# A change to a kernel

A Trainium2 kernel in raw Bass. Each change is traced through the code before it is run; then its result is given, and at the end why.

## The inputs

From the reference program:

~~~python
kernel_name = 'mk_decoder_postln_d1_seqx_r4_2c579a'
~~~

The reference program's inputs, by name, type and shape:

~~~text
x: float32 [8, 512, 256]
ctx_1024: float32 [8, 1024, 256]
L0_attn_Wq: float32 [1024, 256]
L0_attn_Wk: float32 [1024, 256]
L0_attn_Wv: float32 [256, 256]
L0_attn_Wdl: float32 [192, 256]
L0_attn_Wdt: float32 [16, 256]
L0_attn_Wout: float32 [256, 256]
L0_attn_A_log: float32 [16]
L0_attn_dt_bias: float32 [16]
L0_attn_Lp: float32 [16, 12]
L0_attn_ln_g: float32 [256]
L0_attn_ln_b: float32 [256]
L0_xattn_Wq: float32 [256, 256]
L0_xattn_Wk: float32 [256, 256]
L0_xattn_Wv: float32 [256, 256]
L0_xattn_Wo: float32 [256, 256]
L0_xattn_bo: float32 [256]
L0_ffn_gate_w: float32 [32, 256]
L0_ffn_gate_b: float32 [32]
L0_ffn_w1: float32 [32, 257, 1024]
L0_ffn_w2: float32 [32, 1025, 256]
~~~

## The kernel

This version passes the check below. Parts that the changes do not touch are left out, as marked.

~~~python
from contextlib import ExitStack
import numpy as np
import concourse.bass as bass
from concourse import mybir
F32 = mybir.dt.float32
BF16 = mybir.dt.bfloat16
ALU = mybir.AluOpType
ACT = mybir.ActivationFunctionType
AX_X = mybir.AxisListType.X
P = 128
B, T, D = 8, 512, 256
H, S, HD = 16, 64, 16
LV = 12
KV = 1024
E, F = 32, 1024
G = T // P
KD = D // P
# ... lines 18 to 26 left out
NV = D + H * LV
# ... lines 28 to 61 left out
def prologue(nc, sh, dram):
    with ExitStack() as ctx:
        def sb(name, shape, dt=F32):
            return ctx.enter_context(nc.sbuf_tensor(name, shape, dt))
        def sem(name):
            return ctx.enter_context(nc.semaphore(name))
# ... lines 68 to 87 left out
        def _(sp):
# ... lines 89 to 101 left out
        def _(pool):
# ... lines 103 to 112 left out
        def _(pe):
# ... lines 114 to 129 left out
        def _(dve):
# ... lines 131 to 158 left out
        def _(act):
# ... lines 160 to 174 left out
class Lane:
# ... lines 176 to 179 left out
        self.per_batch = n["mid"]
# ... lines 181 to 187 left out
    def count(self, sec, b, name):
        return self.latest(sec, b, (name, 0))
# ... lines 190 to 204 left out
    return sec not in ("pro", "tail"), sec in ("mid", "last", "tail"), sec in ("first", "mid")
def sa_pair(sec, i, lag):
    now, prev, _ = flags(sec)
# ... lines 208 to 210 left out
    now, prev, nxt = flags(section)
# ... lines 212 to 235 left out
def self_attention(nc, sh, dram):
    with ExitStack() as ctx:
        def sb(name, shape, dt=F32):
            return ctx.enter_context(nc.sbuf_tensor(name, shape, dt))
        def sem(name):
            return ctx.enter_context(nc.semaphore(name))
        wq, wk = sb("wq", [P, KD, H * S]), sb("wk", [P, KD, H * S])
        wvl, wo = sb("wvl", [P, KD, NV]), sb("wo", [P, KD, D])
# ... lines 244 to 277 left out
        vl_loaded, w_loaded = sem("sa_vl_loaded"), sem("sa_w_loaded")
        x_loaded, xv_loaded, zeroed = sem("sa_x_loaded"), sem("sa_xv_loaded"), sem("sa_zeroed")
        act_full, act_evac = sem("sa_act_full"), sem("sa_act_evac")
# ... lines 281 to 285 left out
        y_ready, var, rstd_ready, n1_ready = sem("sa_y_ready"), sem("sa_var"), sem("sa_rstd"), sem("sa_n1_ready")
# ... lines 287 to 290 left out
        def _(sp):
# ... lines 292 to 310 left out
        def _(pe):
            def body(sec, b):
# ... lines 313 to 321 left out
                def evacuated_a(name):
                    pe.wait_ge(act_evac, SA_ACT.latest(sec, b, (name, ACT_SLOTS)))
# ... lines 324 to 427 left out
        def _(act):
            def body(sec, b):
                now, prev, nxt = flags(sec)
                bn = b + 1 if now else 0
                def full(name):
                    act.wait_ge(act_full, SA_ACT.count(sec, b, name))
                    return psA[:, SA_ACT.slot(sec, name)]
# ... lines 435 to 505 left out
        def _(pool):
# ... lines 507 to 612 left out
        def _(dve):
# ... lines 614 to 616 left out
            def body(sec, b):
                now, prev, nxt = flags(sec)
                bn = b + 1 if now else 0
                def full(name):
                    dve.wait_ge(dve_full, SA_DVE.count(sec, b, name))
                    return psV[:, SA_DVE.slot(sec, name)]
# ... lines 623 to 668 left out
                if sec == "pro":
                    dve.nop().then_inc(dve_evac, DVE_SLOTS)
                    spread_sums()
                    level_factors()
                    dve.wait_ge(w_loaded, 16 * 5)
                    dve.wait_ge(zeroed, 3)
                    return
                xb = sh.x[:, bass.ds((b - 1) * G, G), :] if prev else None
                for i in range(PAIRS):
# ... lines 678 to 719 left out
                    if i in (3, 4) and prev:
                        for g in (2 * i - 6, 2 * i - 5):
                            src = full(("out", g))
                            nc.vector.tensor_tensor(o[:, g, :], src[:, 0:D], xb[:, g, :], ALU.add).then_inc(dve_evac, 1)
                    if i == 4 and prev:
                        dve.drain()
                        layer_norm_stats(nc, dve, o, stats, mv).then_inc(var, 1)
# ... lines 727 to 732 left out
                    if i == 6 and prev:
                        nc.vector.tensor_tensor(o[:], n1[:], xb, ALU.add)
                        dve.drain()
                        layer_norm_stats(nc, dve, o, stats, mv).then_inc(var, 1)
# ... lines 737 to 752 left out
def load_group_weights(sp, sh, dram, which, n, e0):
    dst = sh.w1[n][:] if which == 1 else sh.w2[n][:]
    dst = dst.rearrange("p (e c) -> p e c", e=EG)
    for j in range(EG):
        e = bass.ds(e0 + j, 1)
        if which == 1:
            src = dram["w1"][e, 0:D, :].rearrange("o (p k) n -> p (o k n)", k=KD)
        else:
            src = dram["w2"][e, 0:F, :].rearrange("o (p c) n -> p (o c n)", c=FC)
        sp.dma_start(dst[:, j, :], src).then_inc((sh.w1_loaded if which == 1 else sh.w2_loaded)[n], 16)
# ... lines 763 to 773 stand in the diff
    a, v = [], []
    if section == "pro":
        a = ["x1T", "q", ("k", 0), ("k", 1), ("v", 0)]
        for pos in range(LEAD):
            m, n = max_step(pos)
            v += m + n
        return a, v
# ... lines 781 to 811 stand in the diff
def per_batch(sec, b, n, k):
    return b * n + k
def cross_attention(nc, sh, dram):
    with ExitStack() as ctx:
        def sb(name, shape, dt=F32):
            return ctx.enter_context(nc.sbuf_tensor(name, shape, dt))
        def sem(name):
            return ctx.enter_context(nc.semaphore(name))
        early, half, scores, values = Region(sh.w1[0]), Region(sh.w2[0]), Region(sh.w1[1]), Region(sh.w2[1])
        KP, QP = early.take(2, 3, KV, dt=BF16), early.take(2, 3, T, dt=BF16)
        R, cT, wq = early.take(KV), early.take(KD, KV), early.take(KD, D)
        Kst, Qst = zip(*((r.take(8, KV, dt=BF16), r.take(8, T, dt=BF16)) for r in (half, scores)))
        x1T, xs = half.take(KD, T), half.take(G, D)
# ... lines 825 to 827 left out
        wo, zero = sb("cwo", [P, KD, D]), sb("zero", [P, 1])
        gw = sb("gw", [P, KD, E])
        gb, bo = sb("gb", [E, 1]), sb("bo", [P, D])
        x2T, oT = sb("x2T", [P, KD, T]), sb("oT", [P, KD, T])
        mx = sb("mx", [P, 2, 16, 2])
        nm, nr = sb("nm", [P, 16]), sb("nr", [P, 16])
        NM = sb("NM", [P, 8, 16], BF16)
# ... lines 835 to 838 left out
        o2 = sb("o2", [P, G, D])
        stats, mv, rstd = sb("cstats", [P, G, 6]), sb("cmv", [P, G, 2]), sb("crstd", [P, G, 1])
        L, L2 = sb("L", [E, T]), sb("L2", [E, T])
        P8p, mgp = sb("P8", [P, T]), sb("mg", [P, D])
        P8, mg = P8p[0:E], mgp[0:E]
# ... lines 844 to 846 left out
        psV = ctx.enter_context(nc.psum_tensor("cpsV", [P, 3, BANK], F32))
        acc = ctx.enter_context(nc.psum_tensor("cacc", [P, BANK], F32))
        qk_loaded, w_loaded, ctx_loaded, zeroed = sem("ca_wqk"), sem("ca_w"), sem("ca_ctx"), sem("ca_zeroed")
# ... lines 850 to 859 stand in the diff
            eng.wait_ge(whole_ready, count)
            if n < 2:
                high, mid, low, r = KP[:, n, 0, :], KP[:, n, 1, :], KP[:, n, 2, :], R[:]
            else:
                high, mid, low = QP[:, :, 0, :], QP[:, :, 1, :], QP[:, :, 2, :]
                r = R[:].rearrange("p (h t) -> p h t", h=2)
            zeros = zero[:].broadcast_to([P, KV]) if n < 2 else zero[:].unsqueeze(2).broadcast_to([P, 2, T])
            ops.tensor_tensor(high, r, zeros, ALU.add)
            eng.drain()
            ops.tensor_tensor(r, r, high, ALU.subtract)
            eng.drain()
            ops.tensor_tensor(mid, r, zeros, ALU.add)
            eng.drain()
            ops.tensor_tensor(low, r, mid, ALU.subtract)
            eng.drain().then_inc(parts_ready, 1)
        ctx_b = lambda b: dram["ctxT"][:, bass.ds(b * KV, KV)].rearrange("(k p) t -> p k t", p=P)
        xb = lambda b: sh.x[:, bass.ds(b * G, G), :]
        @block.sync
        def _(sp):
            for dst, src in ((wq, "cWqT"), (wk, "cWkT")):
                sp.dma_start(dst[:], dram[src].rearrange("(k p) n -> p k n", p=P)).then_inc(qk_loaded, 16)
            sp.dma_start(cT[:], ctx_b(0)).then_inc(ctx_loaded, 16)
            for dst, src in ((wv, "cWvT"), (wo, "cWoT"), (gw, "gateT")):
# ... lines 883 to 893 stand in the diff
                             nmT[:]).then_inc(nm_stacked, 16)
# ... lines 895 to 927 stand in the diff
                        load_group_weights(sp, sh, dram, 1, 1, EG)
                        sp.wait_ge(av_done, B * STEPS)
                        load_group_weights(sp, sh, dram, 2, 1, EG)
# ... lines 931 to 933 left out
        def _(pe):
            def body(sec, b):
                now, prev, nxt = flags(sec)
                def take_a(name, after=None):
                    pe.wait_ge(act_evac, CA_ACT.latest(sec, b, (name, 0), (after, 2)))
# ... lines 939 to 942 left out
                def evacuated_a(name):
                    pe.wait_ge(act_evac, CA_ACT.count(sec, b, name) + 2)
                def transpose_x(name, src):
# ... lines 946 to 950 left out
                    last.then_inc(act_full, 1)
                def project_k(hk):
                    out = take_a(("k", hk))
                    for n in range(2):
                        for k in range(KD):
                            last = nc.tensor.matmul(out[:, n * BANK:(n + 1) * BANK], wk[:, k, hk * P:(hk + 1) * P],
                                                    cT[:, k, n * BANK:(n + 1) * BANK], start=(k == 0), stop=(k == KD - 1))
                    last.then_inc(act_full, 1)
                def project_q():
                    out = take_a("q", after="x1T")
                    for hk in range(2):
                        for k in range(KD):
                            last = nc.tensor.matmul(out[:, hk * T:(hk + 1) * T], wq[:, k, hk * P:(hk + 1) * P], x1T[:, k, :],
                                                    start=(k == 0), stop=(k == KD - 1))
                    last.then_inc(act_full, 1)
                def project_v(hv):
                    out = take_a(("v", hv))
                    for c in range(KT):
                        for k in range(KD):
                            last = nc.tensor.matmul(out[:, c * P:(c + 1) * P], cT[:, k, c * P:(c + 1) * P],
                                                    wv[:, k, hv * P:(hv + 1) * P], start=(k == 0), stop=(k == KD - 1))
# ... lines 972 to 979 stand in the diff
                        g, half = 2 * (pos % 2) + k // 2, k % 2
                        nc.tensor.matmul(out, Qst[q // 2][0:ROWS, hh, g * P:(g + 1) * P],
                                         Kst[q // 2][0:ROWS, hh, half * BANK:(half + 1) * BANK],
                                         start=True, stop=True).then_inc(dve_full, 1)
                def max_transpose(pos):
                    for name in max_step(pos)[1]:
                        done = (pos // KT - 1)
                        pe.wait_ge(nm_ready, b * QUADS + done + 1)
# ... lines 988 to 990 left out
                def values(bb, s):
                    q, c = s // KT, s % KT
                    if c == 0:
                        pe.wait_ge(acc_evac, bb * QUADS + q + 1)
                        if q == 0:
                            pe.wait_ge(act_evac, v0_evacuated(bb))
                        if q == 2:
                            evacuated_a(("v", 1))
                    for jj in range(4):
                        last = nc.tensor.matmul(acc[BLK * jj:BLK * (jj + 1), :], Vc[:, c, 4 * q + jj, :],
                                                Pr[:, (2 * s + jj // 2) % 4, (jj % 2) * T:(jj % 2 + 1) * T],
                                                start=(c == 0), stop=(c == KT - 1))
                    last.then_inc(av_done, 1)
# ... lines 1004 to 1010 left out
                def o_transposes(bb, q):
                    out = take_v(("otr", q))
                    pe.wait_ge(acc_evac, bb * QUADS + q + 2)
                    for g in range(G):
                        last = nc.tensor.transpose(out[:, g * P:(g + 1) * P], OT[:, g * P:(g + 1) * P], sh.ident[:])
                    last.then_inc(dve_full, 1)
                if sec == "pro":
# ... lines 1018 to 1020 left out
                    pe.wait_ge(ctx_loaded, 16)
                    project_k(0)
                    project_k(1)
                    pe.wait_ge(w_loaded, 16 * 5)
                    project_v(0)
                    pe.wait_ge(zeroed, 4)
                    for pos in range(LEAD):
                        max_scores(pos, 0, 1, 2, 3)
                        max_transpose(pos)
# ... lines 1030 to 1044 stand in the diff
                        for pp in range(2):
                            out = take_a(("s", s, pp))
                            for n in range(2):
                                hh = 4 * (q % 2) + 2 * pp + n
                                last = nc.tensor.matmul(out[:, n * T:(n + 1) * T],
# ... lines 1050 to 1115 stand in the diff
                        max_transpose(s + LEAD)
            sections(pe, body)
        @block.scalar
# ... lines 1119 to 1124 stand in the diff
                    act.wait_ge(act_full, CA_ACT.count(sec, b, name))
                    return psA[:, CA_ACT.slot(sec, name)]
                def to_rows(name, dst):
                    nc.scalar.copy(dst[:].rearrange("p k t -> p (k t)"), full(name)).then_inc(act_evac, 1)
# ... lines 1129 to 1135 stand in the diff
                    act.drain().then_inc(whole_ready, 1)
                def evac_k(hk):
                    evac_whole(hk, ("k", hk))
                def evac_q():
                    evac_whole(2, "q")
                def evac_v(hv):
                    src = full(("v", hv)).rearrange("p (c h d) -> p c h d", c=KT, d=HD)
                    nc.scalar.copy(Vc[:, :, 8 * hv:8 * hv + 8, 0:HD], src).then_inc(act_evac, 1)
                if sec == "pro":
# ... lines 1145 to 1147 left out
                    evac_k(1)
# ... lines 1149 to 1151 left out
                for s in range(STEPS if now else TAIL_STEPS):
                    if now:
                        for pp in range(2):
                            src = full(("s", s, pp))
                            if pp == 0 and (s >= 2 or prev):
# ... lines 1157 to 1182 stand in the diff
                        act.wait_ge(av_done, (bb * QUADS + q + 1) * KT)
                        nc.scalar.copy(OT[:], acc[:]).then_inc(acc_evac, 1)
            sections(act, body)
        @block.gpsimd
        def _(pool):
            for t in (Vc, NM, P8p, mgp):
                nc.gpsimd.memset(t[:], 0.0)
            pool.drain()
            nc.gpsimd.memset(Vc[:, :, :, HD:HD + 1], 1.0).then_inc(zeroed, 1)
            pool.drain()
            for k in Kst:
# ... lines 1194 to 1215 stand in the diff
            dve.nop().then_inc(dve_evac, 3)
            dve.nop().then_inc(p8_saved, 16)
            nc.vector.memset(zero[:], 0.0)
            dve.drain().then_inc(zeroed, 1)
            def body(sec, b):
                now, prev, nxt = flags(sec)
# ... lines 1222 to 1251 stand in the diff
                            dve.wait_ge(nm_stacked, g_done * 16)
                        nc.vector.tensor_copy(nmT[:], src[0:48, 0:P // 2].bitcast(BF16))
                        dve.drain().then_inc(nmt_ready, 1)
                        dve.nop().then_inc(dve_evac, 1)
                def outputs(q):
                    src = full(("otr", q)).rearrange("p (g j c) -> p g j c", g=G, c=BLK)
                    nc.vector.reciprocal(rec[:], src[:, :, :, HD])
                    dve.drain()
                    ov = O[:].rearrange("p g (h c) -> p g h c", c=HD)
                    for g in range(G):
                        last = nc.vector.tensor_tensor(ov[:, g, 4 * q:4 * q + 4], src[:, g, :, 0:HD],
                                                       rec[:, g].unsqueeze(2).broadcast_to([P, 4, HD]), ALU.mult)
                    dve.drain().then_inc(o_ready, 1)
                    dve.nop().then_inc(dve_evac, 1)
                if sec == "pro":
                    for count, n in enumerate((2, 0, 1)):
                        parts(dve, nc.vector, n, count + 1)
                    dve.wait_ge(w_loaded, 16 * 5)
# ... lines 1270 to 1301 stand in the diff
                            nc.vector.max(m8[:], L[:])
                            dve.drain()
# ... lines 1304 to 1329 stand in the diff
        def sb(name, shape, dt=F32):
            return ctx.enter_context(nc.sbuf_tensor(name, shape, dt))
        def sem(name):
            return ctx.enter_context(nc.semaphore(name))
# ... lines 1334 to 1343 left out
        b_loaded, b1_full, zeroed, mg_ready = sem("ex_b"), sem("ex_b1"), sem("ex_zeroed"), sem("ex_mg")
        h_full, h_evac, ht_full, z_ready, h_ready = (
            sem("ex_h_full"), sem("ex_h_evac"), sem("ex_ht_full"), sem("ex_z"), sem("ex_h_ready"))
        o_full, o_evac, o_saved = sem("ex_o_full"), sem("ex_o_evac"), sem("ex_o_saved")
        block = ctx.enter_context(nc.Block())
        @block.sync
        def _(sp):
# ... lines 1351 to 1361 left out
        def _(pool):
# ... lines 1363 to 1371 left out
        def _(pe):
            pe.nop().then_inc(h_full, 2)
            pe.nop().then_inc(o_full, 2)
# ... lines 1375 to 1407 left out
        def _(act):
            act.nop().then_inc(h_evac, 1)
            act.nop().then_inc(o_saved, 32)
            act.wait_ge(zeroed, 1)
            with act.Fori(0, GROUPS // 2) as it:
                for n in range(2):
                    act.wait_ge(h_full, it * 2 + n + 3)
                    nc.scalar.copy(hS[:], psH[:]).then_inc(h_evac, 1)
# ... lines 1416 to 1425 left out
        def _(dve):
            dve.nop().then_inc(z_ready, 1)
            dve.nop().then_inc(o_evac, 1)
# ... lines 1429 to 1431 left out
            with dve.Fori(0, GROUPS // 2) as it:
                for n in range(2):
                    dve.wait_ge(ht_full, it * 2 + n + 1)
                    nc.vector.tensor_tensor(
                        z[:], psT[:].rearrange("p c (j b) -> p c j b", b=BLK)[:, :, :, 0:B],
                        b1T[:, :, bass.ds(it * (2 * EG) + EG * n, EG)].unsqueeze(3).broadcast_to([P, FC, EG, B]),
                        ALU.add).then_inc(z_ready, 1)
def combine(nc, sh, dram, out):
    with ExitStack() as ctx:
        def sb(name, shape, dt=F32):
            return ctx.enter_context(nc.sbuf_tensor(name, shape, dt))
        def sem(name):
            return ctx.enter_context(nc.semaphore(name))
# ... lines 1445 to 1452 left out
        loaded, bias_added = [sem(f"co_loaded_{n}") for n in range(2)], sem("co_bias")
        full, summed, var, rstd_ready, y_ready = sem("co_full"), sem("co_summed"), sem("co_var"), sem("co_rstd"), sem("co_y")
        saved = [sem(f"co_saved_{n}") for n in range(2)]
        block = ctx.enter_context(nc.Block())
        @block.sync
        def _(sp):
            first = 2 * D
            sp.dma_start(oall[:, 0:2].rearrange("e b d -> e (b d)"), sh.o_dram[:, 0:first]).then_inc(loaded[0], 16)
            sp.dma_start(oall[:, 2:B].rearrange("e b d -> e (b d)"), sh.o_dram[:, first:]).then_inc(loaded[1], 16)
            with sp.Fori(0, B // 2 - 1) as it:
                for n in range(2):
                    sp.wait_ge(full, it * 2 + n + 1)
                    sp.dma_start(p8[n][:], sh.p8_dram[:, bass.ds(it * (2 * T) + (2 + n) * T, T)]).then_inc(sh.p8_loaded[n], 16)
        @block.tensor
        def _(pe):
            pe.nop().then_inc(summed, 2)
            def batch(b, n, count):
                pe.wait_ge(sh.p8_loaded[n], count * 16 + 16)
                pe.wait_ge(summed, count * 2 + n + 1)
# ... lines 1472 to 1475 left out
                last.then_inc(full, 1)
# ... lines 1477 to 1484 left out
        def _(dve):
# ... lines 1486 to 1490 left out
            with dve.Fori(0, B // 2) as it:
                for n in range(2):
                    dve.wait_ge(full, it * 2 + n + 1)
# ... lines 1494 to 1497 left out
                    layer_norm_stats(nc, dve, r[n], stats, mv[n]).then_inc(var, 1)
        @block.gpsimd
        def _(pool):
            with pool.Fori(0, B // 2) as it:
                for n in range(2):
                    pool.wait_ge(var, it * 2 + n + 1)
# ... lines 1504 to 1509 left out
                    nc.gpsimd.tensor_scalar(shift[n][:, :, 0], shift[n][:, :, 0], -1.0, None, ALU.mult
                                            ).then_inc(rstd_ready, 1)
        @block.scalar
        def _(act):
            act.nop().then_inc(y_ready, 2)
            for n in range(2):
                act.nop().then_inc(saved[n], 16)
            with act.Fori(0, B // 2) as it:
                for n in range(2):
                    act.wait_ge(rstd_ready, it * 2 + n + 1)
# ... lines 1520 to 1528 left out
def decoder_layer(nc, dram, out):
    sh = Shared()
    with ExitStack() as ctx:
        sh.x = ctx.enter_context(nc.sbuf_tensor("x_tok", [P, B * G, D], F32))
        sh.ident = ctx.enter_context(nc.sbuf_tensor("ident", [P, P], F32))
        sh.identb = ctx.enter_context(nc.sbuf_tensor("identb", [P, P], BF16))
        sh.mhalf = ctx.enter_context(nc.sbuf_tensor("mhalf", [P, 8], F32))
        sh.eps = ctx.enter_context(nc.sbuf_tensor("eps", [P, 8], F32))
        sh.mT = ctx.enter_context(nc.sbuf_tensor("mT", [P, KD, E, B], F32))
        sh.p8_dram = nc.dram_tensor("p8_scratch", (E, B * T), F32, kind="Internal").ap()
        sh.o_dram = nc.dram_tensor("o_scratch", (E, B * D), F32, kind="Internal").ap()
# ... lines 1540 to 1545 left out
        with ExitStack() as weights:
            sh.w1, sh.w2 = ([weights.enter_context(nc.sbuf_tensor(f"w{k}_{n}", [P, WCOLS], F32)) for n in range(2)]
# ... lines 1548 to 1552 left out
            sh.p8 = [weights.enter_context(nc.sbuf_tensor(f"p8_{n}", [E, T], F32)) for n in range(2)]
            sh.b2_loaded = weights.enter_context(nc.semaphore("b2_loaded"))
            sh.p8_loaded = [weights.enter_context(nc.semaphore(f"p8_loaded_{n}")) for n in range(2)]
# ... lines 1556 to 1562 stand in the diff
    a = {n: np.asarray(v) for n, v in inputs.items()}
    t = lambda n: np.ascontiguousarray(a[n].T)
    feature_major = lambda v: np.ascontiguousarray(v.transpose(2, 0, 1)).reshape(D, -1)
    arrays = {
# ... lines 1567 to 1570 left out
        "Lp": a["L0_attn_Lp"].reshape(1, -1), "ln_g": a["L0_attn_ln_g"][None], "ln_b": a["L0_attn_ln_b"][None],
        "dt_bias": np.ascontiguousarray(np.tile(a["L0_attn_dt_bias"], B)[:, None]),
        "A_log": np.ascontiguousarray(np.tile(a["L0_attn_A_log"], B)[:, None]),
# ... lines 1574 to 1579 left out
    dram = {n: nc.dram_tensor("in_" + n, v.shape, mybir.dt.from_np(v.dtype), kind="ExternalInput").ap()
# ... lines 1581 to 1585 left out
~~~

## The check

Each version is built for the chip and then run in the instruction-level simulator with its race detector on. The run must end, and the outputs must be finite and agree with the reference within bounds. A version can fail by a data race, a semaphore race, a deadlock, NaN or inf, wrong values, a read of memory that it has not written, or a refusal by the build. The simulator fills memory that was never written with NaN and refuses most reads of bytes that still belong to an earlier tile.

## Change 1, to the kernel above

~~~diff
--- before.py
+++ after.py
@@ -763,11 +763,15 @@
 QUADS, KT = 4, KV // P
 STEPS = QUADS * KT
 LEAD = 12
-TAIL_STEPS = 20
+TAIL_STEPS = 18
 CA_SCALE = HD ** -0.5
 ROWS = 6 * HD
-Q_PARTS = (0, 0, 1, 0, 2, 1)
-K_PARTS = (0, 1, 0, 2, 0, 1)
+Q_PARTS = (0, 0, 0, 1, 1, 2)
+K_PARTS = (0, 1, 2, 0, 1, 0)
+STACKED = 16 * 2 * len(Q_PARTS)
+OUTPUTS, X1T, PROJECT_V1, PROJECT_Q, MERGE, PROJECT_O, NORM = 1, 0, 1, 2, 3, 5, 7
+PROJECT_K, X2T, COPY_X2, GATE, GATE_EXP, TOP8, TOP8_T, PICK, PICK_T = (7, 11), 9, 10, 11, 13, 14, 15, 16, 17
+PROJECT_V0 = 17
 def max_step(pos):
     return [("m", pos, k) for k in range(4)], ([("nmT", pos // KT - 1)] if pos % KT == 0 and pos else [])
 def ca_jobs(section):
@@ -781,31 +785,25 @@
     now, prev, nxt = section != "tail", section != "first", section in ("first", "mid")
     for s in range(STEPS if now else TAIL_STEPS):
         if now:
-            m, n = max_step(s + LEAD)
-            if nxt or s + LEAD < STEPS:
-                v += m[:2]
             a += [("s", s, 0), ("s", s, 1)]
-            if s == 2:
-                a.append(("v", 1))
+            a += [("v", 1)] * (s == PROJECT_V1)
         if prev:
-            if s == 2:
-                v.append(("otr", 3))
-            if s == 4:
-                a.append("oT")
-            if s in (6, 7):
-                v += [("wo", 2 * (s - 6)), ("wo", 2 * (s - 6) + 1)]
-            if s == 12:
-                a.append("x2T")
-            v += {13: ["lg"], 17: ["p8T"], 18: ["mg"], 19: ["mT"]}.get(s, [])
-        if now and s % KT == 2 and s > KT:
-            v.append(("otr", s // KT - 1))
+            a += {MERGE: ["oT"], X2T: ["x2T"]}.get(s, [])
         if nxt:
-            a += {5: ["x1T"], 7: [("k", 0)], 10: [("k", 1)], 13: ["q"], 20: [("v", 0)]}.get(s, [])
-        if now:
-            if nxt or s + LEAD < STEPS:
-                v += m[2:]
-            if nxt or s + LEAD <= STEPS:
-                v += n
+            a += {X1T: ["x1T"], PROJECT_Q: ["q"], PROJECT_V0: [("v", 0)]}.get(s, [])
+            a += [("k", hk) for hk in range(2) if s == PROJECT_K[hk]]
+        m, n = max_step(s + LEAD)
+        if now and (nxt or s + LEAD < STEPS):
+            v += m[0:2]
+        if s % KT == OUTPUTS and (now and s > KT or prev and s < KT):
+            v.append(("otr", (s // KT - 1) % QUADS))
+        if prev:
+            v += [("wo", g) for g in range(G) if s == PROJECT_O]
+            v += {GATE: ["lg"], TOP8_T: ["p8T"], PICK: ["mg"], PICK_T: ["mT"]}.get(s, [])
+        if now and (nxt or s + LEAD < STEPS):
+            v += m[2:4]
+        if now and (nxt or s + LEAD <= STEPS):
+            v += n
     return a, v
 CA_ACT = Lane({s: ca_jobs(s)[0] for s in SECTIONS}, 2)
 CA_DVE = Lane({s: ca_jobs(s)[1] for s in SECTIONS}, 3)
@@ -850,10 +848,11 @@
         act_full, act_evac = sem("ca_act_full"), sem("ca_act_evac")
         dve_full, dve_evac = sem("ca_dve_full"), sem("ca_dve_evac")
         whole_ready, parts_ready = sem("ca_whole_ready"), sem("ca_parts_ready")
-        stacked, nm_ready, nmt_ready, nm_stacked = (
-            sem("ca_stacked"), sem("ca_nm_ready"), sem("ca_nmt_ready"), sem("ca_nm_stacked"))
+        stacked = [sem(f"ca_stacked_{q}") for q in range(QUADS)]
+        nm_ready, nmt_ready, nm_stacked = sem("ca_nm_ready"), sem("ca_nmt_ready"), sem("ca_nm_stacked")
         av_done, acc_evac, o_ready = sem("ca_av_done"), sem("ca_acc_evac"), sem("ca_o_ready")
-        var, rstd_ready, x2_ready, xs_ready = sem("ca_var"), sem("ca_rstd"), sem("ca_x2"), sem("ca_xs")
+        var, rstd_ready = sem("ca_var"), sem("ca_rstd")
+        bo_added, x2_ready, x2_copied, xs_ready = sem("ca_bo_added"), sem("ca_x2"), sem("ca_x2_copied"), sem("ca_xs")
         l_ready, e_ready, p8_ready, p8_saved = sem("ca_l"), sem("ca_e"), sem("ca_p8"), sem("ca_p8_saved")
         block = ctx.enter_context(nc.Block())
         def parts(eng, ops, n, count):
@@ -883,11 +882,15 @@
                 sp.dma_start(dst[:], dram[src].rearrange("(k p) n -> p k n", p=P)).then_inc(w_loaded, 16)
             sp.dma_start(bo[:], dram["bo"].broadcast_to([P, D])).then_inc(w_loaded, 16)
             sp.dma_start(gb[:], dram["gate_b"]).then_inc(w_loaded, 16)
-            def stack(b, hk, first=False):
-                sp.wait_ge(parts_ready, 2 if first else b * 3 + 3)
+            def stack(b, q, free=None):
+                hk, heads, rows = q // 2, slice(4 * (q % 2), 4 * (q % 2) + 4), slice(64 * (q % 2), 64 * (q % 2) + 64)
+                if free is not None:
+                    sp.wait_ge(act_full, free)
+                if q == 0:
+                    sp.wait_ge(parts_ready, b * 3 + 2)
                 for r in range(6):
-                    sp.dma_start(Kst[hk][HD * r:HD * (r + 1)], KP[:, hk, K_PARTS[r], :]).then_inc(stacked, 16)
-                    sp.dma_start(Qst[hk][HD * r:HD * (r + 1)], QP[:, hk, Q_PARTS[r], :]).then_inc(stacked, 16)
+                    sp.dma_start(Kst[hk][r:ROWS:6, heads], KP[rows, hk, K_PARTS[r], :]).then_inc(stacked[q], 16)
+                    sp.dma_start(Qst[hk][r:ROWS:6, heads], QP[rows, hk, Q_PARTS[r], :]).then_inc(stacked[q], 16)
             def stack_max(b, q):
                 sp.wait_ge(nmt_ready, b * QUADS + q + 1)
                 sp.dma_start(Qst[q // 2][ROWS:ROWS + 3, 4 * (q % 2):4 * (q % 2) + 4, :].rearrange("p h t -> p (h t)"),
@@ -895,33 +898,38 @@
             def body(sec, b):
                 now, prev, nxt = flags(sec)
                 if sec == "pro":
-                    stack(0, 0, first=True)
+                    stack(0, 0)
+                    sp.wait_ge(parts_ready, 3)
+                    stack(0, 1)
                     stack_max(0, 0)
+                    stack(0, 2)
                 if now:
-                    if prev:
-                        sp.wait_ge(act_full, CA_ACT.count(sec, b, ("s", 0, 1)))
-                    stack(b, 1)
+                    stack(b, 3, free=CA_ACT.count(sec, b, ("s", 0, 1)) if prev else None)
+                    sp.wait_ge(act_full, CA_ACT.count(sec, b, ("v", 1)))
                     if nxt:
-                        sp.wait_ge(act_full, CA_ACT.count(sec, b, ("v", 1)))
                         sp.dma_start(cT[:], ctx_b(b + 1)).then_inc(ctx_loaded, 16)
                     else:
-                        sp.wait_ge(stacked, b * 384 + 384)
-                        sp.wait_ge(act_full, CA_ACT.count(sec, b, ("v", 1)))
+                        for q in range(QUADS):
+                            sp.wait_ge(stacked[q], (b + 1) * STACKED)
                         load_group_weights(sp, sh, dram, 1, 0, 0)
                     stack_max(b, 1)
                     stack_max(b, 2)
-                    if not nxt:
-                        sp.wait_ge(act_full, CA_ACT.count(sec, b, ("s", 16, 1)))
-                        load_group_weights(sp, sh, dram, 2, 0, 0)
                     if nxt:
-                        sp.wait_ge(act_full, CA_ACT.count(sec, b, ("s", 16, 1)))
-                        stack(b + 1, 0)
+                        stack(b + 1, 0, free=CA_ACT.count(sec, b, ("s", 8, 1)))
+                if nxt:
+                    sp.wait_ge(parts_ready, b * 3 + 6)
                 if prev:
                     sp.wait_ge(p8_ready, b)
                     sp.dma_start(sh.p8_dram[:, bass.ds((b - 1) * T, T)], P8).then_inc(p8_saved, 16)
                 if now:
+                    if nxt:
+                        stack(b + 1, 1, free=CA_ACT.count(sec, b, ("s", 16, 1)))
+                    else:
+                        sp.wait_ge(act_full, CA_ACT.count(sec, b, ("s", 16, 1)))
+                        load_group_weights(sp, sh, dram, 2, 0, 0)
                     stack_max(b, 3)
                     if nxt:
+                        stack(b + 1, 2, free=CA_ACT.count(sec, b, ("s", 24, 1)))
                         stack_max(b + 1, 0)
                     else:
                         sp.wait_ge(act_full, CA_ACT.count(sec, b, ("s", STEPS - 1, 1)))
@@ -972,8 +980,8 @@
                     last.then_inc(act_full, 1)
                 def max_scores(pos, *ks):
                     q = pos // KT % QUADS
-                    if pos % KT == 0 and q % 2 == 0 and 0 in ks:
-                        pe.wait_ge(stacked, ((b + pos // STEPS) * 2 + q // 2 + 1) * 192)
+                    if pos % KT == 0 and 0 in ks:
+                        pe.wait_ge(stacked[q], (b + pos // STEPS) * STACKED + STACKED)
                     for k in ks:
                         out = take_v(max_step(pos)[0][k])
                         hh = 4 * (q % 2) + pos % KT // 2
@@ -1030,15 +1038,6 @@
                     return
                 for s in range(STEPS if now else TAIL_STEPS):
                     q, c = s // KT, s % KT
-                    maxima = now and (nxt or s + LEAD < STEPS)
-                    if now and s:
-                        pe.wait_ge(act_evac, CA_ACT.count(sec, b, ("s", s - 1, 1)) + 2)
-                        values(b, s - 1)
-                    elif prev and s == 0:
-                        pe.wait_ge(act_evac, CA_ACT.start[sec] + 2 + ((b - 1) * CA_ACT.per_batch if sec == "mid" else 0))
-                        values(b - 1, STEPS - 1)
-                    if maxima:
-                        max_scores(s + LEAD, 0, 1)
                     if now:
                         if c == 0:
                             pe.wait_ge(nm_stacked, (b * QUADS + q + 1) * 16)
@@ -1050,66 +1049,73 @@
                                                         Kst[q // 2][0:ROWS + 3, hh, c * P:(c + 1) * P],
                                                         Qst[q // 2][0:ROWS + 3, hh, :], start=True, stop=True)
                             last.then_inc(act_full, 1)
+                    maxima = now and (nxt or s + LEAD < STEPS)
+                    if maxima:
+                        max_scores(s + LEAD, 0, 1)
+                    if s % KT == OUTPUTS and (now and s > KT or prev and s < KT):
+                        o_transposes(b if s > KT else b - 1, (s // KT - 1) % QUADS)
                     if prev:
-                        if s == 2:
-                            o_transposes(b - 1, 3)
-                        if s in (6, 7):
-                            if s == 6:
-                                evacuated_a("oT")
-                            for g in (2 * (s - 6), 2 * (s - 6) + 1):
+                        if s == PROJECT_O:
+                            evacuated_a("oT")
+                            for g in range(G):
                                 out = take_v(("wo", g))
                                 for k in range(KD):
                                     last = nc.tensor.matmul(out[:, 0:D], oT[:, k, g * P:(g + 1) * P], wo[:, k, :],
                                                             start=(k == 0), stop=(k == KD - 1))
                                 last.then_inc(dve_full, 1)
-                        if s == 13:
+                        if s == GATE:
                             out = take_v("lg")
                             evacuated_a("x2T")
                             for k in range(KD):
                                 last = nc.tensor.matmul(out[0:E, :], gw[:, k, :], x2T[:, k, :],
                                                         start=(k == 0), stop=(k == KD - 1))
                             last.then_inc(dve_full, 1)
-                        if s == 17:
+                        if s == TOP8_T:
                             pe.wait_ge(p8_ready, b)
                             out = take_v("p8T")
                             for g in range(G):
                                 last = nc.tensor.transpose(out[:, g * P:(g + 1) * P], P8p[:, g * P:(g + 1) * P],
                                                            sh.ident[:])
                             last.then_inc(dve_full, 1)
-                        if s == 18:
+                        if s == PICK:
                             out = take_v("mg", after="p8T")
                             for g in range(G):
                                 last = nc.tensor.matmul(out[0:E, 0:D], P8T[:, g, :], o2[:, g, :],
                                                         start=(g == 0), stop=(g == G - 1))
                             last.then_inc(dve_full, 1)
-                        if s == 19:
+                        if s == PICK_T:
                             out = take_v("mT", after="mg")
                             for k in range(KD):
                                 last = nc.tensor.transpose(out[:, k * P:(k + 1) * P],
                                                            mgp[:].rearrange("e (p k) -> e k p", k=KD)[:, k, :], sh.ident[:])
                             last.then_inc(dve_full, 1)
-                    if now and c == 2 and q:
-                        o_transposes(b, q - 1)
-                    if now and s == 2:
+                    if now and s == PROJECT_V1:
                         project_v(1)
-                    if prev and s == 4:
+                    if prev and s == MERGE:
                         pe.wait_ge(o_ready, b * QUADS)
                         transpose_x("oT", O)
-                    if prev and s == 12:
+                    if prev and s == X2T:
                         pe.wait_ge(x2_ready, b)
                         transpose_x("x2T", o2)
                     if nxt:
-                        if s == 5:
+                        if s == X1T:
                             pe.wait_ge(xs_ready, b + 1)
                             transpose_x("x1T", xs)
-                        if s in (7, 10):
-                            if s == 7:
-                                pe.wait_ge(ctx_loaded, b * 16 + 32)
-                            project_k(s // 10)
-                        if s == 13:
+                        if s == PROJECT_Q:
                             project_q()
-                        if s == 20:
+                        for hk in range(2):
+                            if s == PROJECT_K[hk]:
+                                if hk == 0:
+                                    pe.wait_ge(ctx_loaded, b * 16 + 32)
+                                project_k(hk)
+                        if s == PROJECT_V0:
                             project_v(0)
+                    if now and s:
+                        pe.wait_ge(act_evac, CA_ACT.count(sec, b, ("s", s - 1, 1)) + 2)
+                        values(b, s - 1)
+                    elif prev and s == 0:
+                        pe.wait_ge(act_evac, CA_ACT.start[sec] + 2 + ((b - 1) * CA_ACT.per_batch if sec == "mid" else 0))
+                        values(b - 1, STEPS - 1)
                     if maxima:
                         max_scores(s + LEAD, 2, 3)
                     if now and (nxt or s + LEAD <= STEPS):
@@ -1119,6 +1125,7 @@
         def _(act):
             act.nop().then_inc(act_evac, 2)
             act.nop().then_inc(acc_evac, 1)
+            act.nop().then_inc(x2_copied, 1)
             def body(sec, b):
                 now, prev, nxt = flags(sec)
                 def full(name):
@@ -1129,7 +1136,7 @@
                 def evac_whole(n, name):
                     src = full(name)
                     if sec != "pro":
-                        act.wait_ge(parts_ready, (b + 1) * 3 + n)
+                        act.wait_ge(parts_ready, (b + 1) * 3 + (n + 1) % 3)
                     elif n < 2:
                         act.wait_ge(parts_ready, n + 1)
                     nc.scalar.copy(R[:], src).then_inc(act_evac, 1)
@@ -1157,26 +1164,30 @@
                                 act.wait_ge(av_done, per_batch(sec, b, STEPS, s - 1))
                             nc.scalar.activation(Pr[:, (2 * s + pp) % 4, :], src, ACT.Exp, scale=CA_SCALE
                                                  ).then_inc(act_evac, 1)
-                        if s == 2:
+                        if s == PROJECT_V1:
                             evac_v(1)
                     if prev:
-                        if s == 4:
+                        if s == MERGE:
                             to_rows("oT", oT)
-                        if s == 12:
+                        if s == X2T:
                             to_rows("x2T", x2T)
-                        if s == 15:
+                        if s == COPY_X2:
+                            act.wait_ge(x2_ready, b)
+                            nc.scalar.copy(xb(b - 1), o2[:]).then_inc(x2_copied, 1)
+                        if s == GATE_EXP:
                             act.wait_ge(l_ready, b)
                             nc.scalar.activation(L[:], L[:], ACT.Exp, bias=nm8[:, 0:1], accum_out=sume[:, 0:1])
                             nc.scalar.activation(L2[:], L2[:], ACT.Exp, bias=nm8[:, 0:1])
                             act.drain().then_inc(e_ready, 1)
                     if nxt:
-                        if s == 5:
+                        if s == X1T:
                             to_rows("x1T", x1T)
-                        if s in (7, 10):
-                            evac_k(s // 10)
-                        if s == 13:
+                        if s == PROJECT_Q:
                             evac_q()
-                        if s == 20:
+                        for hk in range(2):
+                            if s == PROJECT_K[hk]:
+                                evac_k(hk)
+                        if s == PROJECT_V0:
                             evac_v(0)
                     if s % KT == 0 and ((now and s) or (prev and s == 0)):
                         bb, q = (b, s // KT - 1) if s else (b - 1, 3)
@@ -1194,22 +1205,31 @@
                 nc.gpsimd.memset(k[ROWS:ROWS + 32], -1.0).then_inc(zeroed, 1)
             pool.drain()
             pool.wait_ge(zeroed, 4)
+            def add_bo(b):
+                nc.gpsimd.tensor_tensor(xb(b), xb(b), bo[:].unsqueeze(1).broadcast_to([P, G, D]), ALU.add
+                                        ).then_inc(bo_added, 1)
             def body(sec, b):
                 now, prev, nxt = flags(sec)
+                if sec == "pro":
+                    pool.wait_ge(w_loaded, 16 * 5)
+                    pool.wait_ge(act_full, CA_ACT.count("pro", 0, "x1T"))
+                    add_bo(0)
                 if nxt:
                     nc.gpsimd.tensor_tensor(xs[:], xb(b + 1), zero[:].unsqueeze(2).broadcast_to([P, G, D]), ALU.add
                                             ).then_inc(xs_ready, 1)
-                if nxt:
-                    pool.wait_ge(stacked, b * 384 + 384)
-                    parts(pool, nc.gpsimd, 0, b * 3 + 4)
+                    pool.drain()
+                    add_bo(b + 1)
+                    for q in range(QUADS):
+                        pool.wait_ge(stacked[q], b * STACKED + STACKED)
+                    parts(pool, nc.gpsimd, 2, b * 3 + 4)
                 if prev:
                     pool.wait_ge(var, b)
                     nc.gpsimd.tensor_tensor(rstd[:, :, 0], mv[:, :, 1], sh.eps[:, 0:G], ALU.add)
                     pool.drain()
                     nc.gpsimd.tensor_tensor(rstd[:, :, 0], rstd[:, :, 0], sh.mhalf[:, 0:G], ALU.pow).then_inc(rstd_ready, 1)
                 if nxt:
-                    for n in (1, 2):
-                        parts(pool, nc.gpsimd, n, b * 3 + (n + 4))
+                    parts(pool, nc.gpsimd, 0, b * 3 + 5)
+                    parts(pool, nc.gpsimd, 1, b * 3 + 6)
             sections(pool, body)
         @block.vector
         def _(dve):
@@ -1222,30 +1242,25 @@
                 def full(name):
                     dve.wait_ge(dve_full, CA_DVE.count(sec, b, name))
                     return psV[:, CA_DVE.slot(sec, name)]
-                def row_maxima(pos, *ks):
-                    m, _ = max_step(pos)
+                def max_jobs(pos, *ks):
+                    m = max_step(pos)[0]
                     q = pos // KT % QUADS
                     for k in ks:
                         row = pos % KT // 2 * 4 + 2 * (pos % 2) + k // 2
                         nc.vector.tensor_reduce(mx[:, q % 2, row, k % 2:k % 2 + 1], full(m[k]), AX_X, ALU.max
                                                 ).then_inc(dve_evac, 1)
-                def max_jobs(pos, *ks, with_scores=True):
-                    _, n = max_step(pos)
-                    q = pos // KT % QUADS
-                    if with_scores:
-                        row_maxima(pos, *ks)
-                    if with_scores and pos % KT == KT - 1:
+                    if pos % KT == KT - 1 and 3 in ks:
                         dve.drain()
                         nc.vector.tensor_reduce(nm[:], mx[:, q % 2], AX_X, ALU.max)
                         dve.drain()
                         nc.vector.tensor_copy(NM[:, 0], nm[:])
                         dve.drain()
                         nc.vector.tensor_tensor(nr[:], nm[:], NM[:, 0], ALU.subtract)
-                        dve.drain()
-                        nc.vector.tensor_copy(NM[:, 1], nr[:])
+                        nc.vector.tensor_tensor(NM[:, 1], nm[:], NM[:, 0], ALU.subtract)
                         dve.drain()
                         nc.vector.tensor_tensor(NM[:, 2], nr[:], NM[:, 1], ALU.subtract).then_inc(nm_ready, 1)
-                    for name in n:
+                def max_rows(pos):
+                    for name in max_step(pos)[1]:
                         src = full(name)
                         g_done = b * QUADS + pos // KT - 1
                         if not (sec == "pro"):
@@ -1270,32 +1285,30 @@
                     dve.wait_ge(zeroed, 4)
                     for pos in range(LEAD):
                         max_jobs(pos, 0, 1, 2, 3)
+                        max_rows(pos)
                     return
                 for s in range(STEPS if now else TAIL_STEPS):
-                    if now and (nxt or s + LEAD < STEPS):
-                        row_maxima(s + LEAD, 0, 1)
+                    maxima = now and (nxt or s + LEAD < STEPS)
+                    if maxima:
+                        max_jobs(s + LEAD, 0, 1)
+                    if s % KT == OUTPUTS and (now and s > KT or prev and s < KT):
+                        outputs((s // KT - 1) % QUADS)
                     if prev:
-                        if s == 2:
-                            outputs(3)
-                        if s in (6, 7):
-                            for g in (2 * (s - 6), 2 * (s - 6) + 1):
-                                nc.vector.tensor_tensor(o2[:, g, :], full(("wo", g))[:, 0:D], bo[:], ALU.add
+                        if s == PROJECT_O:
+                            dve.wait_ge(bo_added, b)
+                            dve.wait_ge(x2_copied, b)
+                            for g in range(G):
+                                nc.vector.tensor_tensor(o2[:, g, :], full(("wo", g))[:, 0:D], xb(b - 1)[:, g, :], ALU.add
                                                         ).then_inc(dve_evac, 1)
-                        if s == 8:
-                            dve.drain()
-                            nc.vector.tensor_tensor(o2[:], o2[:], xb(b - 1), ALU.add)
-                        if s == 9:
                             dve.drain()
                             layer_norm_stats(nc, dve, o2, stats, mv).then_inc(var, 1)
-                        if s == 10:
+                        if s == NORM:
                             dve.wait_ge(rstd_ready, b)
                             for g in range(G):
                                 nc.vector.tensor_scalar(o2[:, g, :], o2[:, g, :], mv[:, g, 0:1], rstd[:, g, 0:1],
                                                         ALU.subtract, ALU.mult)
                             dve.drain().then_inc(x2_ready, 1)
-                        if s == 11:
-                            nc.vector.tensor_copy(xb(b - 1), o2[:])
-                        if s == 13:
+                        if s == GATE:
                             nc.vector.tensor_scalar(L[:], full("lg")[0:E, :], gb[:, 0:1], None, ALU.add
                                                     ).then_inc(dve_evac, 1)
                             dve.drain()
@@ -1304,26 +1317,26 @@
                             nc.vector.tensor_scalar(nm8[:], m8[:, 0:1], -1.0, None, ALU.mult)
                             nc.vector.match_replace(L2[:], m8[:], L[:], -3.0e38)
                             dve.drain().then_inc(l_ready, 1)
-                        if s == 16:
+                        if s == TOP8:
                             dve.wait_ge(e_ready, b)
                             dve.wait_ge(p8_saved, b * 16)
                             nc.vector.reciprocal(rsum[:], sume[:])
                             nc.vector.tensor_tensor(P8, L[:], L2[:], ALU.subtract)
                             dve.drain()
                             nc.vector.tensor_scalar(P8, P8, rsum[:, 0:1], None, ALU.mult).then_inc(p8_ready, 1)
-                        if s == 17:
+                        if s == TOP8_T:
                             nc.vector.tensor_copy(P8T[:], full("p8T").rearrange("p (g e) -> p g e", g=G)[:, :, 0:E]
                                                   ).then_inc(dve_evac, 1)
-                        if s == 18:
+                        if s == PICK:
                             nc.vector.tensor_copy(mg, full("mg")[0:E, 0:D]).then_inc(dve_evac, 1)
-                        if s == 19:
+                        if s == PICK_T:
                             nc.vector.tensor_copy(sh.mT[:, :, :, bass.ds(b - 1, 1)].rearrange("p k e o -> p k (e o)"),
                                                   full("mT")[:, 0:KD * P].rearrange("p (k e) -> p k e", k=KD)[:, :, 0:E]
                                                   ).then_inc(dve_evac, 1)
-                    if now and s % KT == 2 and s > KT:
-                        outputs(s // KT - 1)
+                    if maxima:
+                        max_jobs(s + LEAD, 2, 3)
                     if now and (nxt or s + LEAD <= STEPS):
-                        max_jobs(s + LEAD, 2, 3, with_scores=nxt or s + LEAD < STEPS)
+                        max_rows(s + LEAD)
             sections(dve, body)
 def experts(nc, sh, dram):
     with ExitStack() as ctx:
@@ -1556,7 +1569,7 @@
             experts(nc, sh, dram)
             combine(nc, sh, dram, out)
 def _heads_inner(w):
-    return np.ascontiguousarray(w.reshape(D, 2, 8, HD).transpose(0, 1, 3, 2)).reshape(D, D)
+    return np.ascontiguousarray(w.reshape(D, QUADS, 4, HD).transpose(0, 1, 3, 2)).reshape(D, D)
 def kernel(**inputs):
     import concourse.bacc as _bacc
     from concourse.bass_utils import run_bass_kernel_spmd as _run
~~~

### Trace

1. The hunks in order.
   - Constants: TAIL_STEPS 20→18, new Q_PARTS/K_PARTS order, STACKED = 16·2·6 = 192, named step numbers.
   - `ca_jobs`: new order for both PSUM lanes.
   - Semaphores: `stacked` becomes four; `bo_added` and `x2_copied` are new.
   - SP: `stack` works per quad, with partition step 6 in Kst/Qst and 64-row halves of KP/QP; last-batch weight loads move.
   - PE: one stacked wait per quad, scores first, `values` later, projections moved.
   - ACT: parts_ready formula, x2 copy into `xb(b-1)`, steps moved.
   - Pool: `add_bo`, parts order 2, 0, 1.
   - DVE: `max_jobs`/`max_rows` split, bo folded into xb, NM[:, 1] computed directly.
   - `_heads_inner`: grouping by quads.

2. Do the stacked rows still hold matching numbers? Weight columns are now (quad, d, 4 heads), so a projection puts head h of a quad at partition 64·(q%2)+4d+h. `KP[rows, hk, K_PARTS[r], :]` walks 64 rows d-major. `Kst[hk][r:ROWS:6, heads]` is 16 partitions (r=5: 5…95), 4 heads, KV: 16·4=64, same order. The head index stays 4q+j, as `hh` expects. The pairs (K,Q) are (0,0),(1,0),(2,0),(0,1),(1,1),(0,2), the same set as before. Rows 96–98 stay with `stack_max`. The step lies in dim 0, and the Trainium skill warns for DMA only about later dims stepping partitions. Legal and equal.

3. Do parts counts agree? Pro: DVE runs `enumerate((2, 0, 1))`, and PE jobs are x1T, q, k0, k1. Pool in batch b takes 2, 0, 1 with whole counts 3b+4, 5, 6; ACT evacuates q at s=2, k0 at 7, k1 at 11. The ACT wait is 3(b+1)+(n+1)%3: q→3b+3, k0→3b+4, k1→3b+5. R is therefore split before each overwrite. `stack(b+1,0)` waits (b+1)·3+2=3b+5, meaning QP and KP[:,0] are finished; quads 2 and 3 come after `parts_ready, b * 3 + 6`. Pro waits 2, then 3. Correct.

4. Is any stack early, or a count met by the wrong DMA? Each stacked[q] gains 192 per batch. PE at pos 32 (s=20) waits (b+1)·192+192. Pool waits for all four at (b+1)·192 before overwriting QP/KP. The next increment of stacked[0] needs parts_ready 3b+5, after that Pool wait, and needs act_full of (s,8,1), after PE's own wait for that quad. The others follow 3b+6. Only full totals are awaited, which suits the skill's DMA warning about in-flight increments sharing a semaphore.

5. Are Kst/Qst free? Quad 0 is read by scores s=0…7 and rewritten after (s,8,1) is full; quad 1 after (s,16,1), quad 2 after (s,24,1), quad 3 after (s,0,1) of the next batch. The skill states that matmuls start and complete in program order, so these counts cover earlier reads, including maxima issued 12 steps earlier. Closed.

6. Does SP's queue create a cycle? Middle batch: `stack(b,3)` needs score 0, whose nm_stacked came at the end of the preceding body. v1 is full at s=1, ctx loads, nmT at s=4 and 12, then parts 0 (k0, s=7) and parts 1 (k1, s=11), p8_ready at s=14, then (s,16,1), nmT at s=20, (s,24,1), nmT at s=28. The consumers are later: stacked[0] at s=20, stacked[1] at s=28, stacked[2] at s=4 and stacked[3] at s=12 of the respective batch. Pool's `var` wait comes from DVE s=5, and DVE NORM at s=7 needs only parts 2 before rstd. No cycle.

7. Can delayed `values` jam PE and ACT? At step s, a projection takes the slot of (s,0). Its exp waits av_done for values(s-2), issued in PE step s-1. For s=0 it waits 32b-1; for s=1, 32b, reached in step 0. At s=9, `o_transposes` waits acc_evac from ACT step 8, which follows values(7) in PE step 8. At s=1 it is the same with batch b-1: acc_evac 4(b-1)+5. None waits on something later in PE's queue.

8. Vc: v0 is projected at s=17. values(15), the last read of heads 0–7, is in step 16, so full(v0) implies it finished. v1 at s=1 follows values(b-1,31) at the end of step 0. Both steps are the earliest possible and both hold. cT is reloaded only after v1, its last reader.

9. Lane order. v list: m0,m1; otr; wo/lg/p8T/mg/mT; m2,m3; nmT; PE and DVE follow the same order. a list: scores, then one other job per step at most (0 x1T, 1 v1, 2 q, 3 oT, 7 k0, 9 x2T, 11 k1, 17 v0). Mid totals: 128+4+4+4+4=144, divisible by 3; 64+8=72, even; static slots stay valid. In the tail, PICK_T=17 lies within 18 steps, and outputs occur only at s=1. In the last section pos 31 is at s=19, and the remaining nmT at s=20 uses `<=`.

10. Who orders xb and o2? `add_bo(0)` waits for x1T full. `add_bo(b+1)` follows `pool.drain()` after the xs copy reads it. DVE at s=5 waits bo_added ≥ b, which counts add_bo(b-1). It overwrites o2 only after `x2_copied` ≥ b: nop 1 plus b-1 copies. The ACT copy waits x2_ready b, after DVE's xb read. PE's o2 reads (x2T, mg) precede evacuations DVE has already seen. bo is covered by w_loaded 80. The pro source of the transpose is left out, but Pool writes no xs in pro.

11. NM: `NM[:, 1]` from nm and NM[:, 0], both behind a drain, does not read nr, so the missing drain between the two subtractions matters to neither. After them `dve.drain()` precedes NM[:, 2]. The arithmetic is fp32 before one bf16 rounding, as before. The pos%8==7 block runs only with 3 in ks, after all four maxima.

12. p8 chain: lg 11, exp 13, top8 14, transpose 15 behind p8_ready b, mg 16, mT 17; each `after=` names the prior job. P8 is rewritten only after p8_saved.

13. Last-batch weights: w1[0] loads over KP, QP, R, cT, wq after all four stacked totals and v1; w2[0] over Kst[0], Qst[0], x1T, xs after (s,16,1). The readers are past. w1[1] still waits for step 31.

14. Weighing: no fault found. The riskiest access is ACT's Vc write for v0 at s=17, closed by `values(b, s - 1)` of step 16 ahead of `project_v(0)` on PE's in-order matmuls. Next is the o2 rewrite, closed by `dve.wait_ge(x2_copied, b)`. The remaining doubt is in the omitted Lane and pro lines. The forecast is a pass.

Verdict before the run: it passes the check (chance of passing: 85 in 100).

### Result

The version passed the check. It also gave the right result on a Trainium2 chip.

## Why change 1 passed

A near version failed with a semaphore race:

~~~text
SemaphoreRace: PE (I-3924) waits for semaphore $158 ca_stacked >= 192, which can be met by SP (I-3604) (incremented it to 16), SP (I-3605) (incremented it to 32), SP (I-3606) (incremented it to 48), SP (I-3607) (incremented it to 64), SP (I-3608) (incremented it to 80), SP (I-3609) (incremented it to 96), SP (I-3610) (incremented it to 112), SP (I-3611) (incremented it to 128), SP (I-3612) (incremented it to 144), SP (I-3613) (incremented it to 160), SP (I-3614) (incremented it to 176), SP (I-3615) (incremented it to 192) and also by SP (I-3608) (incremented it to 80), SP (I-3609) (incremented it to 96), SP (I-3610) (incremented it to 112), SP (I-3611) (incremented it to 128), SP (I-3612) (i [cut]
~~~

From that version to this one:

~~~diff
--- before.py
+++ after.py
@@ -849,6 +849,6 @@
         dve_full, dve_evac = sem("ca_dve_full"), sem("ca_dve_evac")
         whole_ready, parts_ready = sem("ca_whole_ready"), sem("ca_parts_ready")
-        stacked, nm_ready, nmt_ready, nm_stacked = (
-            sem("ca_stacked"), sem("ca_nm_ready"), sem("ca_nmt_ready"), sem("ca_nm_stacked"))
+        stacked = [sem(f"ca_stacked_{q}") for q in range(QUADS)]
+        nm_ready, nmt_ready, nm_stacked = sem("ca_nm_ready"), sem("ca_nmt_ready"), sem("ca_nm_stacked")
         av_done, acc_evac, o_ready = sem("ca_av_done"), sem("ca_acc_evac"), sem("ca_o_ready")
         var, rstd_ready = sem("ca_var"), sem("ca_rstd")
@@ -883,10 +883,13 @@
             sp.dma_start(bo[:], dram["bo"].broadcast_to([P, D])).then_inc(w_loaded, 16)
             sp.dma_start(gb[:], dram["gate_b"]).then_inc(w_loaded, 16)
-            def stack(b, q):
+            def stack(b, q, free=None):
                 hk, heads, rows = q // 2, slice(4 * (q % 2), 4 * (q % 2) + 4), slice(64 * (q % 2), 64 * (q % 2) + 64)
-                sp.wait_ge(parts_ready, b * 3 + 2 + hk)
+                if free is not None:
+                    sp.wait_ge(act_full, free)
+                if q == 0:
+                    sp.wait_ge(parts_ready, b * 3 + 2)
                 for r in range(6):
-                    sp.dma_start(Kst[hk][r:ROWS:6, heads], KP[rows, hk, K_PARTS[r], :]).then_inc(stacked, 16)
-                    sp.dma_start(Qst[hk][r:ROWS:6, heads], QP[rows, hk, Q_PARTS[r], :]).then_inc(stacked, 16)
+                    sp.dma_start(Kst[hk][r:ROWS:6, heads], KP[rows, hk, K_PARTS[r], :]).then_inc(stacked[q], 16)
+                    sp.dma_start(Qst[hk][r:ROWS:6, heads], QP[rows, hk, Q_PARTS[r], :]).then_inc(stacked[q], 16)
             def stack_max(b, q):
                 sp.wait_ge(nmt_ready, b * QUADS + q + 1)
@@ -897,35 +900,35 @@
                 if sec == "pro":
                     stack(0, 0)
+                    sp.wait_ge(parts_ready, 3)
                     stack(0, 1)
                     stack_max(0, 0)
                     stack(0, 2)
                 if now:
-                    if prev:
-                        sp.wait_ge(act_full, CA_ACT.count(sec, b, ("s", 0, 1)))
-                    stack(b, 3)
+                    stack(b, 3, free=CA_ACT.count(sec, b, ("s", 0, 1)) if prev else None)
                     sp.wait_ge(act_full, CA_ACT.count(sec, b, ("v", 1)))
                     if nxt:
                         sp.dma_start(cT[:], ctx_b(b + 1)).then_inc(ctx_loaded, 16)
                     else:
-                        sp.wait_ge(stacked, (b * QUADS + 4) * STACKED)
+                        for q in range(QUADS):
+                            sp.wait_ge(stacked[q], (b + 1) * STACKED)
                         load_group_weights(sp, sh, dram, 1, 0, 0)
                     stack_max(b, 1)
                     stack_max(b, 2)
                     if nxt:
-                        sp.wait_ge(act_full, CA_ACT.count(sec, b, ("s", 8, 1)))
-                        stack(b + 1, 0)
+                        stack(b + 1, 0, free=CA_ACT.count(sec, b, ("s", 8, 1)))
+                if nxt:
+                    sp.wait_ge(parts_ready, b * 3 + 6)
                 if prev:
                     sp.wait_ge(p8_ready, b)
                     sp.dma_start(sh.p8_dram[:, bass.ds((b - 1) * T, T)], P8).then_inc(p8_saved, 16)
                 if now:
-                    sp.wait_ge(act_full, CA_ACT.count(sec, b, ("s", 16, 1)))
                     if nxt:
-                        stack(b + 1, 1)
+                        stack(b + 1, 1, free=CA_ACT.count(sec, b, ("s", 16, 1)))
                     else:
+                        sp.wait_ge(act_full, CA_ACT.count(sec, b, ("s", 16, 1)))
                         load_group_weights(sp, sh, dram, 2, 0, 0)
                     stack_max(b, 3)
                     if nxt:
-                        sp.wait_ge(act_full, CA_ACT.count(sec, b, ("s", 24, 1)))
-                        stack(b + 1, 2)
+                        stack(b + 1, 2, free=CA_ACT.count(sec, b, ("s", 24, 1)))
                         stack_max(b + 1, 0)
                     else:
@@ -979,5 +982,5 @@
                     q = pos // KT % QUADS
                     if pos % KT == 0 and 0 in ks:
-                        pe.wait_ge(stacked, ((b + pos // STEPS) * QUADS + q + 1) * STACKED)
+                        pe.wait_ge(stacked[q], (b + pos // STEPS) * STACKED + STACKED)
                     for k in ks:
                         out = take_v(max_step(pos)[0][k])
@@ -1217,5 +1220,6 @@
                     pool.drain()
                     add_bo(b + 1)
-                    pool.wait_ge(stacked, (b * QUADS + 4) * STACKED)
+                    for q in range(QUADS):
+                        pool.wait_ge(stacked[q], b * STACKED + STACKED)
                     parts(pool, nc.gpsimd, 2, b * 3 + 4)
                 if prev:
~~~

The code puts two quads' stacking transfers in flight together. In "pro", `stack(0, 0)` enqueues 12 DMAs and SP goes on to `stack(0, 1)`.

In the near version all quads incremented one `stacked`. `stack(0, 1)` waited only for `parts_ready` at 0·3+2+0 = 2, which `stack(0, 0)` had already met. The message lists I-3604 to I-3615 as the intended twelve (12·16 = 192), then an alternative set starting at I-3608, with the rest cut. Quad 1's DMAs, likely those in the cut part, could supply the missing increments before quad 0 had landed.

The rule comes from the message, and the Trainium skill's DMA page agrees: transfers need not complete in the order of their queue, and two in flight on one semaphore can fill each other's count.

Here `stacked = [sem(f"ca_stacked_{q}") for q in range(QUADS)]` and `.then_inc(stacked[q], 16)` leave exactly one quad's twelve behind each 192. Between batches, Pool waits for all four at `b * STACKED + STACKED` before its first `parts`. SP's next increments need `parts_ready` 3b+5 for quad 0 and 3b+6 for quads 1 and 2, and quad 3 comes later. The extra waits `sp.wait_ge(parts_ready, 3)` and `b * 3 + 6` replace the old `+ hk` term.

The trace in hindsight. The forecast was right. Step 4 decided it: it names the four separate totals, the Pool wait on all of them and the later `parts_ready` thresholds, and cites the warning about in-flight increments that the near version's message bears out. Step 14 ranks the Vc write as riskiest instead, but its closing line holds. Recounted: 6·2·16 = 192; mid lanes 128+4+4+4+4 = 144 and 64+8 = 72; parts thresholds 3b+3, 3b+4, 3b+5; v0 at step 17 after values(15) in step 16. The pass settles step 14's remaining doubt, the omitted Lane and pro lines, on which steps 9 and 10 lean.

To carry over. When a stacking step is cut into smaller DMA groups that may be in flight together, check that each awaited total can be reached only by its own group, and that the group's next-round increments are ordered behind every wait on the current total or behind the increments which that wait counts.
